# A change to a kernel

A Trainium2 kernel in raw Bass. Each change is traced through the code before it is run; then its result is given, and at the end why.

## The inputs

From the reference program:

~~~python
kernel_name = 'mk_adaln_d1_jaxref_r4_1b4b87'
~~~

The reference program's inputs, by name, type and shape:

~~~text
L0_attn_x: float32 [8, 512, 512]
L0_attn_Wk: float32 [512, 512]
L0_attn_Wv: float32 [512, 512]
L0_attn_Wr: float32 [512, 512]
L0_attn_Wo: float32 [512, 512]
L0_attn_time_decay: float32 [16, 32]
L0_attn_time_first: float32 [16, 32]
L0_ffn_w_gate_up: float32 [4096, 512]
L0_ffn_w_proj: float32 [512, 2048]
L0_c: float32 [8, 512]
L0_wmod: float32 [512, 3072]
~~~

## The kernel

This version passes the check below. Parts that the changes do not touch are left out, as marked.

~~~python
import math
from contextlib import ExitStack
import concourse.bass as bass
from concourse import mybir
F32 = mybir.dt.float32
F32R = mybir.dt.float32r
BF16 = mybir.dt.bfloat16
ALU = mybir.AluOpType
ACT = mybir.ActivationFunctionType
P = 128
B = 8
T = 512
D = 512
HID = 2048
KD = D // P
TT = T // P
GROUP = 64
NJ = HID // P
N_GU = KD * (2 * HID // 512)
N_PIECES = N_GU + NJ
HOLD_A, HOLD_B = 24, 5
PPB = N_PIECES // B
LN_EPS = 1e-5
DEN_EPS = 1e-6
W_MIN, W_MAX = math.exp(-10.0), math.exp(10.0)
RMS_EPS = 2.0 ** -23
SCALE_MIN = 1.0011717677116394e-08
TERNARY_EDGE = 257.0 / 512.0
SA, CA, GA, SB, CB, GB = range(6)
COL_SA, COL_CA, COL_SB, COL_CB = (4 * n for n in range(4))
def piece_gu(k, h):
    return k * (2 * HID // 512) + h // 512, h % 512
def attn_ffn_block(nc, x, w_attn, pieces, c_t, wmod, decay_in, first_in, out):
    gates_dram = nc.dram_tensor("gates_scratch", (2, B, D), F32, kind="Internal").ap()
    x2_dram = nc.dram_tensor("x2_scratch", (B, T, D), F32, kind="Internal").ap()
    x_v = x.rearrange("b (t p) d -> b p t d", p=P)
    x2_v = x2_dram.rearrange("b (t p) d -> b p t d", p=P)
    out_v = out.rearrange("b (t p) d -> b p t d", p=P)
    w_attn_v = w_attn.rearrange("w (k p) n -> w p k n", p=P)
    wmod_v = wmod.rearrange("(k p) (m n) -> m p k n", p=P, n=D)
    with ExitStack() as ctx:
        def sem(name):
            return ctx.enter_context(nc.semaphore(name))
        def keep(name, shape, dt, stack=ctx):
            return stack.enter_context(nc.sbuf_tensor(name, shape, dt))
        bank = [ctx.enter_context(nc.psum_tensor(f"bank{n}", [P, 512], F32)) for n in range(8)]
        with ExitStack() as early:
            keep("gap0", [P, 12, 512], F32, early)
            gates = keep("gates", [P, 2, 512], F32, early)
            gate_signs = keep("gate_signs", [P, 2, 512], F32, early)
            mod_rows = keep("mod_rows", [P, 4, 512], F32, early)
            keep("gap1", [P, 4, 512], F32, early)
            wmod_sb = keep("wmod_sb", [P, 6, KD, 512], F32, early)
        wq = keep("wq", [P, N_PIECES, 512], F32R)
        xn = keep("xn", [P, TT, D], F32)
        h_t = keep("h_t", [P, KD, T], F32)
        rw = [keep(f"rw{n}", [P, KD, T], F32) for n in range(2)]
        xres = keep("xres", [P, TT, D], F32)
        mod_cols = keep("mod_cols", [P, 16, B], F32)
        ident = keep("ident", [P, P], F32)
        group_mean = keep("group_mean", [P, P], BF16)
        ones = keep("ones", [P, 4], F32)
        minus_half = keep("minus_half", [P, TT], F32)
        decay = keep("decay", [P, KD], F32)
        first = keep("first", [P, KD], F32)
        c_cols = keep("c_cols", [P, KD, B], F32)
        c_silu = keep("c_silu", [P, KD, B], F32)
        ln_st = keep("ln_st", [P, TT, 6], F32)
        ln_mv = keep("ln_mv", [P, 5, TT], F32)
        ln_mean = keep("ln_mean", [P, TT], F32)
        ln_ve = keep("ln_ve", [P, TT], F32)
        rstd = keep("rstd", [P, TT], F32)
        ms = keep("ms", [P, TT], F32)
        inv = keep("inv", [P, TT], F32)
# ... lines 75 to 90 left out
        ga_rows = keep("ga_rows", [P, D], F32, phase1)
# ... lines 92 to 100 left out
        gb_rows = keep("gb_rows", [P, D], F32, phase2)
        phase2.close()
        x2 = [h_t, rw[0]]
        yt2 = xres
        cols_in = sem("cols_in")
        c_in = sem("c_in")
        x0_in = [sem(f"x0_in{t}") for t in range(TT)]
        wmod_chunk_in = [[sem(f"wmod_in{m}_{k}") for k in range(KD)] for m in (SA, CA)]
        wmod_in = {m: sem(f"wmod_in{m}") for m in (SB, CB, GA, GB)}
        wa_in = [sem(f"wa_in{n}") for n in range(4)]
        raw_in = [sem(f"raw_in{n}") for n in range(2)]
        xn_in = sem("xn_in")
        xres_in = sem("xres_in")
        gates_out = sem("gates_out")
        ga_in = sem("ga_in")
        x2_out = sem("x2_out")
        x2_in = sem("x2_in")
        gb_in = sem("gb_in")
        out_out = sem("out_out")
        consts = sem("consts")
        ident_zero = sem("ident_zero")
        mean_zero = sem("mean_zero")
        silu_c = sem("silu_c")
        decay1 = sem("decay1")
        decay_ready = sem("decay_ready")
        mod_filled = sem("mod_filled")
        mod_read = sem("mod_read")
        gate_step = sem("gate_step")
        ln_stats = sem("ln_stats")
        ln_step = sem("ln_step")
        ln_var = sem("ln_var")
        ln_rstd = sem("ln_rstd")
        xn_ready = sem("xn_ready")
        t1_filled = sem("t1_filled")
# ... lines 135 to 147 left out
        y_filled = sem("y_filled")
        y_read = sem("y_read")
# ... lines 150 to 174 left out
        KVR_BANKS = [(0, 1, 2), (4, 5, 6)]
        WO_BANKS = (2, 0, 1, 2)
        WO_BANKS_END = (7, 4, 5, 6)
        T1_BANKS = (4, 5, 6, 7)
        MEAN_BANK = 3
        def batches(eng, one):
            one(0, 0, True, False)
            with eng.Fori(0, B // 2 - 1) as pair:
                one(pair * 2 + 1, 1, False, False)
                one(pair * 2 + 2, 0, False, False)
            one(B - 1, 1, False, True)
        def at(i):
            return bass.ds(i, 1)
        PER_BATCH = NJ + 3
        def slot_chunk(i, j, is_first, is_last):
            before = 1 if (j >= 2 or is_first) else 0
            if not is_last:
                before += (j > 11) + (j > 13)
            return i * PER_BATCH + (1 + j + before)
        def slot_ssq(i):
            return i * PER_BATCH + 3
        def slot_rows(i, half):
            return i * PER_BATCH + (14 if half == 0 else 17)
        SLOT_SSQ_END = B * PER_BATCH + 1 - 2
        block = ctx.enter_context(nc.Block())
        @block.sync
        def _(sp):
            sp.dma_start(c_cols[:], c_t).then_inc(c_in, 16)
            def load_wmod_chunks(m, chunks):
                for k in chunks:
                    sp.dma_start(wmod_sb[:, m, k], wmod_v[m, :, k]).then_inc(wmod_chunk_in[m][k], 16)
            load_wmod_chunks(SA, (0, 1))
            for t in range(TT):
# ... lines 208 to 215 left out
            for q in range(2):
                sp.dma_start(raw[:, q], pieces[q]).then_inc(raw_in[q], 16)
            def rows_of(rows, i):
                return rows[i] if isinstance(i, int) else rows[at(i)].rearrange("a p t d -> p (a t) d")
            def tile_of(rows, i, t):
                return rows[i, :, t] if isinstance(i, int) else rows[at(i), :, t].rearrange("a p d -> p (a d)")
            def gate_of(g, i):
                row = gates_dram[g, i:i + 1, :] if isinstance(i, int) else gates_dram[g, at(i), :]
                return row.broadcast_to([P, D])
            def load_later(n):
                if n < 4:
                    m = (SB, CB, GA, GB)[n]
                    sp.dma_start(wmod_sb[:, m], wmod_v[m]).then_inc(wmod_in[m], 16)
                elif n == 4:
                    sp.dma_start(wa[:, 3], w_attn_v[3]).then_inc(wa_in[3], 16)
                else:
                    sp.dma_start(xres[:], x_v[0]).then_inc(xres_in, 16)
            def load_pieces(i, is_first, is_last):
                for n in range(PPB):
                    if is_last and n + 2 >= PPB:
                        break
                    sp.wait_ge(sign_ready, i * PPB + n + 1)
                    if isinstance(i, int):
                        src = pieces[i * PPB + n + 2]
                    else:
                        src = pieces[at(i * PPB + (n + 2))].rearrange("a p n -> p (a n)")
                    sp.dma_start(raw[:, n % 2], src).then_inc(raw_in[n % 2], 16)
                    if is_first:
                        load_later(n)
            def store_x2(i):
                for t in range(TT):
                    sp.wait_ge(x2_ready, i * TT + t + 1)
                    sp.dma_start(tile_of(x2_v, i, t), xres[:, t]).then_inc(x2_out, 16)
            def attention(i, parity, is_first, is_last):
                if not is_last:
                    sp.wait_ge(t1_filled, (i + 1) * KD)
                    sp.dma_start(xn[:], rows_of(x_v, i + 1)).then_inc(xn_in, 16)
                load_pieces(i, is_first, is_last)
                if is_first:
                    sp.wait_ge(gate_step, 4)
                    sp.dma_start(gates_dram.rearrange("g b d -> b g d"),
                                 gates[0:B]).then_inc(gates_out, 16)
                    sp.wait_ge(gates_out, 16)
                    sp.dma_start(ga_rows[:], gate_of(0, 0)).then_inc(ga_in, 16)
                    return
                if is_last:
                    sp.wait_ge(y_filled, (B - 1) * TT + 1)
                    sp.dma_start(x2[0][:], x2_v[0]).then_inc(x2_in, 16)
                store_x2(i - 1)
                sp.wait_ge(x2_out, i * TT * 16)
                sp.dma_start(xres[:], rows_of(x_v, i)).then_inc(xres_in, 16)
                sp.wait_ge(y_read, (i + 1) * TT)
                sp.dma_start(ga_rows[:], gate_of(0, i)).then_inc(ga_in, 16)
            batches(sp, attention)
            store_x2(B - 1)
            sp.wait_ge(x2_out, B * TT * 16)
            sp.wait_ge(wq_ready, N_PIECES)
            sp.dma_start(gb_rows[:], gate_of(1, 0)).then_inc(gb_in, 16)
            def store_out(i, parity):
                for t in range(TT):
                    sp.wait_ge(out_ready, i * TT + t + 1)
                    sp.dma_start(tile_of(out_v, i, t), x2[parity][:, t]).then_inc(out_out, 16)
            def ffn(i, parity, is_first, is_last):
                if not is_first:
                    sp.wait_ge(out_read, i * TT)
                    sp.dma_start(gb_rows[:], gate_of(1, i)).then_inc(gb_in, 16)
                    store_out(i - 1, 1 - parity)
                    if not is_last:
                        sp.wait_ge(out_out, i * TT * 16)
                if not is_last:
                    sp.dma_start(x2[1 - parity][:], rows_of(x2_v, i + 1)).then_inc(x2_in, 16)
            batches(sp, ffn)
            store_out(B - 1, 1)
            sp.wait_ge(out_out, B * TT * 16)
        @block.tensor
        def _(pe):
            def modulation(m, into, filled):
                if m not in (SA, CA):
                    pe.wait_ge(wmod_in[m], 16)
                for k in range(KD):
                    if m in (SA, CA):
                        pe.wait_ge(wmod_chunk_in[m][k], 16)
                    mm = nc.tensor.matmul(bank[into][0:B, :], c_silu[:, k, :], wmod_sb[:, m, k, :],
                                          start=(k == 0), stop=(k == KD - 1))
                mm.then_inc(filled, 1)
            def mod_columns(row, into):
                for c in range(2 * KD):
                    mm = nc.tensor.transpose(bank[into][:, c * B:(c + 1) * B],
                                             mod_rows[0:B, row + c // KD, (c % KD) * P:(c % KD + 1) * P],
                                             ident[0:B, 0:B])
                mm.then_inc(mod_filled, 1)
            def transpose_rows(k, into):
                for t in range(TT):
                    mm = nc.tensor.transpose(bank[into][:, t * P:(t + 1) * P], xn[:, t, k * P:(k + 1) * P], ident[:])
                return mm
            def rows_1(chunks=range(KD)):
                for k in chunks:
                    transpose_rows(k, T1_BANKS[k]).then_inc(t1_filled, 1)
            def mean_of_groups(i, n):
                pe.wait_ge(abs_ready, i * PPB + n + 1)
                if not (isinstance(i, int) and i == 0 and n == 0):
                    pe.wait_ge(mean_read, i * PPB + n)
                nc.tensor.matmul(bank[MEAN_BANK][:], group_mean[:], q_abs[:, n % 2, :],
                                 start=True, stop=True).then_inc(mean_filled, 1)
            def project_out(i, parity, t, banks=WO_BANKS):
                for k in range(KD):
                    mm = nc.tensor.matmul(bank[banks[t]][:], rw[parity][:, k, t * P:(t + 1) * P], wa[:, 3, k, :],
                                          start=(k == 0), stop=(k == KD - 1))
                mm.then_inc(y_filled, 1)
            def attention(i, parity, is_first, is_last):
                for c in range(KD):
# ... lines 327 to 329 left out
                    for w in range(3):
                        if is_first and c == 0 and w == 0:
                            pe.wait_ge(mod_read, 3)
                        if is_first and c == 0:
                            pe.wait_ge(wa_in[w], 16)
                        if c == 0 and not is_first:
                            pe.wait_ge(y_read, (i - 1) * TT + w + 2)
                        for k in range(KD):
                            if c == 0 and w == 0:
                                pe.wait_ge(ht_ready, i * KD + k + 1)
                            mm = nc.tensor.matmul(bank[KVR_BANKS[c % 2][w]][:], wa[:, w, k, c * P:(c + 1) * P],
                                                  h_t[:, k, :], start=(k == 0), stop=(k == KD - 1))
                        mm.then_inc(kvr_filled, 1)
                        tile = 3 * c + w
                        if tile % 2 == 1:
                            mean_of_groups(i, tile // 2)
                pe.wait_ge(kv_read, i * KD + 3)
                pe.wait_ge(er_ready, i * KD + 3)
                if is_first:
                    modulation(SB, WO_BANKS[0], y_filled)
                    modulation(CB, WO_BANKS[1], y_filled)
                    modulation(GA, WO_BANKS[2], y_filled)
                    pe.wait_ge(y_read, 2)
                    pe.wait_ge(mean_read, PPB)
                    mod_columns(2, MEAN_BANK)
                    pe.wait_ge(kv_read, (i + 1) * KD)
                    pe.wait_ge(er_ready, (i + 1) * KD)
                    pe.wait_ge(xn_ready, (i + 2) * TT)
                    rows_1()
                    pe.wait_ge(y_read, 1)
                    modulation(GB, WO_BANKS[3], y_filled)
                    pe.wait_ge(mod_read, 4)
                    pe.wait_ge(wa_in[3], 16)
                    return
                pe.wait_ge(rw_ready, i * KD)
                if is_last:
                    project_out(i - 1, 1 - parity, 0, WO_BANKS_END)
                    pe.wait_ge(kv_read, (i + 1) * KD)
# ... lines 368 to 377 left out
                project_out(i - 1, 1 - parity, 2)
                pe.wait_ge(y_read, i * TT + 1)
                project_out(i - 1, 1 - parity, 3)
            def hold_clock(count):
                for _ in range(count):
                    nc.tensor.matmul(bank[MEAN_BANK][:, 0:P], group_mean[:], group_mean[:], start=True, stop=True)
            pe.wait_ge(consts, 5)
            hold_clock(HOLD_A)
            pe.wait_ge(silu_c, 1)
            modulation(SA, 0, mod_filled)
            modulation(CA, 1, mod_filled)
            pe.wait_ge(xn_ready, TT)
            rows_1((0, 1))
            pe.wait_ge(mod_read, 2)
            mod_columns(0, 2)
            rows_1((2, 3))
# ... lines 394 to 438 left out
            def ffn(i, parity, is_first, is_last):
                if is_first:
                    pe.wait_ge(wq_ready, N_PIECES)
                pe.wait_ge(pair_read, 2 if is_first else slot_rows(i - 1, 1) + 1)
                for j in range(NJ):
                    s = slot_chunk(i, j, is_first, is_last)
                    sp_ = (parity + slot_chunk(0, j, is_first, is_last)) % 2
                    up(s, sp_, parity, j)
                    if j >= 2:
                        if j == 2 and is_first:
                            pe.wait_ge(y_read, (B + 1) * TT)
                        if j == 2 and not is_first:
                            pe.wait_ge(out_read, i * TT)
                        down(i, j - 2)
                    elif not is_first:
                        down(i - 1, NJ - 2 + j)
                    if j == 1 and not is_first:
                        sum_squares(i - 1, slot_ssq(i), (parity + 3) % 2, 1 - parity)
                    if not is_last and j in (11, 13):
                        half = (j - 11) // 2
                        if half == 0:
                            pe.wait_ge(xn_ready, (B + 2 + i) * TT)
                        wait_pair(slot_rows(i, half))
                        rows_2(slot_rows(i, half), (parity + (14, 17)[half]) % 2, half)
# ... lines 463 to 482 left out
        def _(act):
            def modulate(b, k):
                act.wait_ge(t1_filled, b * KD + k + 1)
                nc.scalar.activation(h_t[:, k, :], bank[T1_BANKS[k]][:], ACT.Identity,
                                     scale=mod_col(COL_CA + k, b), bias=mod_col(COL_SA + k, b)
                                     ).then_inc(ht_ready, 1)
            def abs_and_sign(i, n):
                act.wait_ge(raw_in[n % 2], (i * (PPB // 2) + n // 2 + 1) * 16)
                if not (isinstance(i, int) and i == 0 and n < 2):
                    act.wait_ge(wq_ready, i * PPB + n - 1)
                nc.scalar.activation(q_abs[:, n % 2, :], raw[:, n % 2, :], ACT.Abs).then_inc(abs_ready, 1)
                nc.scalar.activation(q_sign[:, n % 2, :], raw[:, n % 2, :], ACT.Sign).then_inc(sign_ready, 1)
            act.wait_ge(c_in, 16)
            nc.scalar.activation(c_silu[:], c_cols[:], ACT.Silu).then_inc(silu_c, 1)
            act.wait_ge(cols_in, 32)
            nc.scalar.activation(decay[:], decay[:], ACT.Exp).then_inc(decay1, 1)
            nc.scalar.activation(first[:], first[:], ACT.Exp).then_inc(decay_ready, 1)
            act.wait_ge(decay1, 1)
            nc.scalar.activation(decay[:], decay[:], ACT.Exp, scale=-1.0).then_inc(decay_ready, 1)
            act.wait_ge(mod_read, 3)
            for k in range(KD):
                modulate(0, k)
            abs_and_sign(0, 0)
            def attention(i, parity, is_first, is_last):
                for c in range(KD):
                    for w in range(3):
                        if w == 0:
                            act.wait_ge(kvr_filled, i * 12 + 3 * c + 1)
                            if not (is_first and c < 2):
                                act.wait_ge(kv_read, i * KD + c - 1)
                            nc.scalar.activation(kw[:, c % 2, :], bank[KVR_BANKS[c % 2][0]][:],
                                                 ACT.Exp).then_inc(exp_ready, 1)
                        if w == 2:
                            act.wait_ge(kvr_filled, i * 12 + 3 * c + 3)
                            if not (is_first and c < 2):
                                act.wait_ge(prod_done, i * KD + c - 1)
                            nc.scalar.activation(er[:, c % 2, :], bank[KVR_BANKS[c % 2][2]][:], ACT.Exp,
                                                 scale=-1.0).then_inc(er_ready, 1)
                        tile = 3 * c + w
                        if tile % 2 == 1:
                            n = tile // 2
                            act.wait_ge(mean_filled, i * PPB + n + 1)
                            if not (is_first and n == 0):
                                act.wait_ge(scale_ready, i * PPB + n)
                            nc.scalar.activation(q_mean[:], bank[MEAN_BANK][:], ACT.Copy).then_inc(mean_read, 1)
                            if n + 1 < PPB:
                                abs_and_sign(i, n + 1)
                            elif not is_last:
                                abs_and_sign(i + 1, 0)
                if not is_last:
                    for k in range(KD):
                        modulate(i + 1, k)
# ... lines 535 to 543 left out
            def ffn(i, parity, is_first, is_last):
                for j in range(NJ):
                    s = slot_chunk(i, j, is_first, is_last)
                    sp_ = (parity + slot_chunk(0, j, is_first, is_last)) % 2
                    act.wait_ge(pair_filled, s + 1)
                    nc.scalar.activation(sg[:, j % 2, :], bank[2 * sp_][:], ACT.Silu).then_inc(silu_ready, 1)
                    act.wait_ge(pair_read, s + 1)
                    wait_hid_used(act, i, j, is_first)
                    nc.scalar.activation(hid_s[:, j % 2, 0, :], hid[:, j % 2, :], ACT.Copy).then_inc(hi_ready, 1)
                    if j == 0:
                        nc.scalar.activation(ssq[:, parity, :], hid[:, 0, :], ACT.Square).then_inc(sq_ready, 1)
                    else:
                        if j == 1 and not is_first:
                            act.wait_ge(ssq_ready, i * (NJ - 1))
                        if j >= 3:
                            act.wait_ge(ssq_ready, i * (NJ - 1) + j - 2)
                        nc.scalar.activation(hid_sq[:, j % 2, :], hid[:, j % 2, :], ACT.Square).then_inc(sq_ready, 1)
                    if not is_last and j in (11, 13):
                        rows_hi(i + 1, (j - 11) // 2, 1 - parity)
            batches(act, ffn)
        @block.vector
        def _(dve):
            nc.vector.memset(minus_half[:], -0.5).then_inc(consts, 1)
            nc.vector.memset(ones[:], 1.0).then_inc(consts, 1)
            nc.vector.memset(group_mean[:], 0.0).then_inc(mean_zero, 1)
            dve.wait_ge(mean_zero, 1)
            nc.vector.memset(group_mean[0:GROUP, 0:GROUP], 1.0 / GROUP).then_inc(consts, 1)
            nc.vector.memset(group_mean[GROUP:P, GROUP:P], 1.0 / GROUP).then_inc(consts, 1)
            def take_part(row, into, filled, count, read):
                dve.wait_ge(filled, count)
                nc.vector.tensor_scalar(mod_rows[0:B, row, :], bank[into][0:B, :], float(row % 2), None,
                                        ALU.add).then_inc(read, 1)
            def take_columns(col, into, count):
                dve.wait_ge(mod_filled, count)
                nc.vector.tensor_copy(mod_cols[:, col:col + 2 * KD, :].rearrange("p c b -> p (c b)"),
                                      bank[into][:, 0:2 * KD * B]).then_inc(mod_read, 1)
            def stats(b, rows):
                for t in range(TT):
                    if isinstance(b, int) and b == 0:
                        dve.wait_ge(x0_in[t], 16)
                    nc.vector.bn_stats(ln_st[:, t, :], rows[:, t, :]).then_inc(ln_stats, 1)
                mean_e, m2_e, mean_o, m2_o = (ln_st[:, :, n] for n in (1, 2, 4, 5))
                dve.wait_ge(ln_stats, (b + 1) * TT)
                nc.vector.tensor_tensor(ln_mv[:, 0, :], mean_e, mean_o, ALU.add).then_inc(ln_step, 1)
                nc.vector.tensor_tensor(ln_mv[:, 1, :], mean_e, mean_o, ALU.subtract).then_inc(ln_step, 1)
                nc.vector.tensor_tensor(ln_mv[:, 2, :], m2_e, m2_o, ALU.add).then_inc(ln_step, 1)
                dve.wait_ge(ln_step, b * 6 + 3)
                nc.vector.tensor_scalar(ln_mean[:], ln_mv[:, 0, :], 0.5, None, ALU.mult).then_inc(ln_step, 1)
                nc.vector.scalar_tensor_tensor(out=ln_mv[:, 3, :], in0=ln_mv[:, 1, :], scalar=0.25,
                                               in1=ln_mv[:, 1, :], op0=ALU.mult, op1=ALU.mult).then_inc(ln_step, 1)
                nc.vector.tensor_scalar(ln_mv[:, 4, :], ln_mv[:, 2, :], 1.0 / D, LN_EPS,
                                        ALU.mult, ALU.add).then_inc(ln_step, 1)
                dve.wait_ge(ln_step, b * 6 + 6)
                nc.vector.tensor_tensor(ln_ve[:], ln_mv[:, 3, :], ln_mv[:, 4, :], ALU.add).then_inc(ln_var, 1)
            def normalize(b, rows):
                dve.wait_ge(ln_rstd, b + 1)
                for t in range(TT):
                    nc.vector.tensor_scalar(xn[:, t, :], rows[:, t, :], ln_mean[:, t:t + 1], rstd[:, t:t + 1],
                                            ALU.subtract, ALU.mult).then_inc(xn_ready, 1)
            stats(0, xn)
            normalize(0, xn)
            take_part(0, 0, mod_filled, 1, mod_read)
            take_part(1, 1, mod_filled, 2, mod_read)
            take_columns(COL_SA, 2, 3)
            dve.wait_ge(decay_ready, 2)
            def clip(i, c):
                dve.wait_ge(exp_ready, i * KD + c + 1)
                nc.vector.tensor_scalar(kw[:, c % 2, :], kw[:, c % 2, :], W_MIN, W_MAX,
                                        ALU.max, ALU.min).then_inc(clip_done, 1)
            def recur(i, c):
                n = i * KD + c + 1
                dve.wait_ge(clip_done, n)
                nc.vector.tensor_tensor(kw[:, c % 2, 0:1], kw[:, c % 2, 0:1], first[:, c:c + 1],
                                        ALU.mult).then_inc(first_done, 1)
                dve.wait_ge(first_done, n)
                nc.vector.tensor_tensor_scan(den[:], decay[:, c:c + 1].to_broadcast([P, T]), kw[:, c % 2, :], 0.0,
                                             ALU.mult, ALU.add).then_inc(den_done, 1)
                dve.wait_ge(kvr_filled, i * 12 + 3 * c + 2)
                nc.vector.tensor_tensor(wv[:], bank[KVR_BANKS[c % 2][1]][:], kw[:, c % 2, :],
                                        ALU.mult).then_inc(kv_read, 1)
                dve.wait_ge(den_done, n)
                nc.vector.tensor_scalar(den[:], den[:], DEN_EPS, None, ALU.add).then_inc(den_eps, 1)
                dve.wait_ge(kv_read, n)
                nc.vector.tensor_tensor_scan(num[:], decay[:, c:c + 1].to_broadcast([P, T]), wv[:], 0.0,
                                             ALU.mult, ALU.add).then_inc(num_done, 1)
            def finish(i, c, parity):
                n = i * KD + c + 1
                dve.wait_ge(er_ready, n)
                dve.wait_ge(den_eps, n)
                nc.vector.scalar_tensor_tensor(out=prod[:], in0=er[:, c % 2, :], scalar=1.0, in1=den[:],
                                               op0=ALU.add, op1=ALU.mult).then_inc(prod_done, 1)
                dve.wait_ge(prod_done, n)
                nc.vector.reciprocal(prod[:], prod[:]).then_inc(rec_done, 1)
                dve.wait_ge(rec_done, n)
                dve.wait_ge(num_done, n)
                nc.vector.tensor_tensor(rw[parity][:, c, :], num[:], prod[:], ALU.mult).then_inc(rw_ready, 1)
            def quantize_abs(i, n, is_first):
                q = i * PPB + n
                a, s, value = q_abs[:, n % 2, :], q_scale[:, n % 2, :], q_val[:, n % 2, :]
                dve.wait_ge(mean_read, q + 1)
                if not (is_first and n < 2):
                    dve.wait_ge(wq_ready, q - 1)
                nc.vector.tensor_scalar(s, q_mean[:], SCALE_MIN, None, ALU.max).then_inc(scale_ready, 1)
                dve.wait_ge(scale_ready, q + 1)
                dve.wait_ge(abs_ready, q + 1)
                nc.vector.tensor_tensor(value, s, a, ALU.subtract).then_inc(rest_ready, 1)
                nc.vector.scalar_tensor_tensor(out=q_mask[:, n % 2, :], in0=s, scalar=TERNARY_EDGE, in1=a,
                                               op0=ALU.mult, op1=ALU.is_lt).then_inc(mask_ready, 1)
                dve.wait_ge(rest_ready, q + 1)
                nc.vector.tensor_tensor(value, a, value, ALU.add).then_inc(value_ready, 1)
            def take_y(i, banks=WO_BANKS, tiles=range(TT)):
                dve.wait_ge(ga_in, (i + 1) * 16)
                for t in tiles:
                    dve.wait_ge(y_filled, (i + 1) * TT + t + 1)
                    if t > 0 or isinstance(i, int) and i > 0:
                        dve.wait_ge(x2_ready, i * TT + t)
                    nc.vector.tensor_tensor(yt1[:], bank[banks[t]][:], ga_rows[:], ALU.mult).then_inc(y_read, 1)
            def attention(i, parity, is_first, is_last):
                for c in range(KD):
                    for w in range(3):
                        if w == 0:
                            if c > 0:
                                finish(i, c - 1, parity)
                            clip(i, c)
                        if w == 1:
                            recur(i, c)
                        tile = 3 * c + w
                        if tile % 2 == 1:
                            quantize_abs(i, tile // 2, is_first)
                        if w == 1 and c == 1 and not is_last:
                            dve.wait_ge(xn_in, (i + 1) * 16)
                            stats(i + 1, xn)
                        if w == 1 and c == 2 and not is_last:
                            normalize(i + 1, xn)
                finish(i, KD - 1, parity)
                if is_first:
                    take_part(2, WO_BANKS[0], y_filled, 1, y_read)
                    take_part(3, WO_BANKS[1], y_filled, 2, y_read)
                    for g in range(2):
                        dve.wait_ge(y_filled, g + 3)
                        nc.vector.tensor_copy(gates[0:B, g, :], bank[WO_BANKS[g + 2]][0:B, :]).then_inc(y_read, 1)
                        if g == 0:
                            take_columns(COL_SB, MEAN_BANK, 4)
                    gate, sign = gates[0:B], gate_signs[0:B]
                    dve.wait_ge(y_read, 4)
                    nc.vector.tensor_scalar(sign, gate, 0.0, 2.0, ALU.is_ge, ALU.mult).then_inc(gate_step, 1)
                    dve.wait_ge(gate_step, 1)
                    nc.vector.tensor_scalar(sign, sign, -1.0, None, ALU.add).then_inc(gate_step, 1)
                    dve.wait_ge(gate_step, 2)
                    nc.vector.tensor_tensor(gate, gate, sign, ALU.mult).then_inc(gate_step, 1)
                    dve.wait_ge(gate_step, 3)
                    nc.vector.scalar_tensor_tensor(out=gate, in0=gate, scalar=0.25, in1=sign,
                                                   op0=ALU.max, op1=ALU.mult).then_inc(gate_step, 1)
                elif not is_last:
                    take_y(i - 1)
            batches(dve, attention)
            take_y(B - 2, WO_BANKS_END, (0,))
            dve.wait_ge(x2_in, 16)
            stats(B, x2[0])
            normalize(B, x2[0])
            take_y(B - 2, WO_BANKS_END, (1, 2, 3))
            def rows_lo(b, half, s, sp_, parity):
# ... lines 706 to 708 left out
                for n in range(2):
                    k = 2 * half + n
                    nc.vector.tensor_scalar(h2f[:, n, :], bank[2 * sp_ + n][:], mod_col(COL_CB + k, b),
                                            mod_col(COL_SB + k, b), ALU.mult, ALU.add).then_inc(h2f_ready, 1)
                for n in range(2):
                    k = 2 * half + n
# ... lines 715 to 737 left out
            def ffn(i, parity, is_first, is_last):
                for j in range(NJ):
                    g = i * NJ + j
                    s = slot_chunk(i, j, is_first, is_last)
                    sp_ = (parity + slot_chunk(0, j, is_first, is_last)) % 2
                    dve.wait_ge(silu_ready, g + 1)
                    if not (is_first and j < 2):
                        dve.wait_ge(sq_ready, g - 1)
                    nc.vector.tensor_tensor(hid[:, j % 2, :], bank[2 * sp_ + 1][:], sg[:, j % 2, :],
                                            ALU.mult).then_inc(pair_read, 1)
                    dve.wait_ge(hi_ready, g + 1)
                    wait_hid_used(dve, i, j, is_first)
                    nc.vector.tensor_tensor(hid_s[:, j % 2, 1, :], hid[:, j % 2, :],
                                            hid_s[:, j % 2, 0, :].bitcast(F32), ALU.subtract).then_inc(lo_ready, 1)
                    if is_first and j < 2:
                        take_y(B - 1, WO_BANKS_END, (2 + j,))
                    if j == 1 and not is_first:
                        take_out(i - 1)
                        mean_square(slot_ssq(i), (parity + 3) % 2)
                    if j == 2 and not is_first:
                        add_residual(i - 1, 1 - parity)
                    if not is_last and j == 8:
                        dve.wait_ge(x2_in, (i + 2) * 16)
                        stats(i + (B + 1), x2[1 - parity])
                    if not is_last and j == 9:
                        normalize(i + (B + 1), x2[1 - parity])
                    if not is_last and j in (11, 13):
                        half = (j - 11) // 2
                        rows_lo(i + 1, half, slot_rows(i, half), (parity + (14, 17)[half]) % 2, 1 - parity)
# ... lines 767 to 799 left out
            def attention(i, parity, is_first, is_last):
                for n in range(PPB):
                    quantize(i, n)
                    if n == 1 and not is_last:
                        root(i + 1)
                if is_last:
                    root(B)
                if not is_first:
                    add_x(i - 1)
# ... lines 809 to 813 left out
            def ffn(i, parity, is_first, is_last):
                for j in range(1, NJ):
                    if j == 2 and not is_first:
                        inverse_rms(i - 1, slot_ssq(i))
                    pool.wait_ge(sq_ready, i * NJ + j + 1)
                    if j > 1:
                        pool.wait_ge(ssq_ready, i * (NJ - 1) + j - 1)
                    nc.gpsimd.tensor_tensor(ssq[:, parity, :], ssq[:, parity, :], hid_sq[:, j % 2, :],
                                            ALU.add).then_inc(ssq_ready, 1)
                    if j == 9 and not is_last:
                        root(i + (B + 1))
            batches(pool, ffn)
            inverse_rms(B - 1, SLOT_SSQ_END)
def kernel(L0_attn_x, L0_attn_Wk, L0_attn_Wv, L0_attn_Wr, L0_attn_Wo, L0_attn_time_decay, L0_attn_time_first,
# ... lines 828 to 845 left out
    args = [nc.dram_tensor(n, a.shape, mybir.dt.from_np(a.dtype), kind="ExternalInput").ap() for n, a in arrays.items()]
    out = nc.dram_tensor("out", (B, T, D), F32, kind="ExternalOutput").ap()
# ... lines 848 to 851 left out
~~~

## The check

Each version is built for the chip and then run in the instruction-level simulator with its race detector on. The run must end, and the outputs must be finite and agree with the reference within bounds. A version can fail by a data race, a semaphore race, a deadlock, NaN or inf, wrong values, a read of memory that it has not written, or a refusal by the build. The simulator fills memory that was never written with NaN and refuses most reads of bytes that still belong to an earlier tile. The race detector takes semaphore waits and drains, with what follows from them, as order. Queue order serves between TensorE's matmuls and transposes, except in the row-tile case below; on another engine it does not order a compute instruction's write after an earlier compute instruction's read, whatever the distance. It also counts as data races, when nothing orders them, two engines on one PSUM bank and 32-partition quadrant, reads included; two matmuls from different row tiles of one tiling mode into one bank and quadrant; and two Pool instructions in which different Q7 cores both read or both write the same 16 partitions, the cores being counted from each operand's start partition. A wait on an engine's compute instruction covers its earlier compute instructions. Most reads of SBUF or PSUM bytes last written under another tensor's name are refused, padding included.

## Change 1, to the kernel above

~~~diff
--- before.py
+++ after.py
@@ -27,11 +27,13 @@
 SCALE_MIN = 1.0011717677116394e-08
 TERNARY_EDGE = 257.0 / 512.0
 SA, CA, GA, SB, CB, GB = range(6)
+SPLIT_PARTS = (GA, GB, SB, CB)
 COL_SA, COL_CA, COL_SB, COL_CB = (4 * n for n in range(4))
 def piece_gu(k, h):
     return k * (2 * HID // 512) + h // 512, h % 512
 def attn_ffn_block(nc, x, w_attn, pieces, c_t, wmod, decay_in, first_in, out):
-    gates_dram = nc.dram_tensor("gates_scratch", (2, B, D), F32, kind="Internal").ap()
+    gates_dram = nc.dram_tensor("gates_scratch", (2 * KD * B, P), F32, kind="Internal").ap()
+    gates_v = gates_dram.rearrange("(g k b) f -> g b k f", g=2, k=KD)
     x2_dram = nc.dram_tensor("x2_scratch", (B, T, D), F32, kind="Internal").ap()
     x_v = x.rearrange("b (t p) d -> b p t d", p=P)
     x2_v = x2_dram.rearrange("b (t p) d -> b p t d", p=P)
@@ -45,12 +47,14 @@
             return stack.enter_context(nc.sbuf_tensor(name, shape, dt))
         bank = [ctx.enter_context(nc.psum_tensor(f"bank{n}", [P, 512], F32)) for n in range(8)]
         with ExitStack() as early:
-            keep("gap0", [P, 12, 512], F32, early)
-            gates = keep("gates", [P, 2, 512], F32, early)
-            gate_signs = keep("gate_signs", [P, 2, 512], F32, early)
+            keep("batch0_pieces", [P, PPB, 512], F32, early)
+            wmod_hi = keep("wmod_hi", [P, 3, KD, 512], F32R, early)
             mod_rows = keep("mod_rows", [P, 4, 512], F32, early)
-            keep("gap1", [P, 4, 512], F32, early)
+            keep("gap", [P, 2, 512], F32, early)
             wmod_sb = keep("wmod_sb", [P, 6, KD, 512], F32, early)
+        with ExitStack() as early:
+            keep("before_wmod", [P, N_PIECES // 2, 512], F32, early)
+            wmod_lo = keep("wmod_lo", [P, 6, KD, 512], F32R, early)
         wq = keep("wq", [P, N_PIECES, 512], F32R)
         xn = keep("xn", [P, TT, D], F32)
         h_t = keep("h_t", [P, KD, T], F32)
@@ -65,6 +69,10 @@
         first = keep("first", [P, KD], F32)
         c_cols = keep("c_cols", [P, KD, B], F32)
         c_silu = keep("c_silu", [P, KD, B], F32)
+        c_split = keep("c_split", [P, KD, 2 * B], F32R)
+        gate_cols = keep("gate_cols", [P, 2 * KD, B], F32)
+        gate_signs = keep("gate_signs", [P, 2 * KD, B], F32)
+        gate_rows = keep("gate_rows", [2 * KD * B, P], F32)
         ln_st = keep("ln_st", [P, TT, 6], F32)
         ln_mv = keep("ln_mv", [P, 5, TT], F32)
         ln_mean = keep("ln_mean", [P, TT], F32)
@@ -106,7 +114,7 @@
         c_in = sem("c_in")
         x0_in = [sem(f"x0_in{t}") for t in range(TT)]
         wmod_chunk_in = [[sem(f"wmod_in{m}_{k}") for k in range(KD)] for m in (SA, CA)]
-        wmod_in = {m: sem(f"wmod_in{m}") for m in (SB, CB, GA, GB)}
+        wmod_in = {m: sem(f"wmod_in{m}") for m in SPLIT_PARTS}
         wa_in = [sem(f"wa_in{n}") for n in range(4)]
         raw_in = [sem(f"raw_in{n}") for n in range(2)]
         xn_in = sem("xn_in")
@@ -121,10 +129,15 @@
         ident_zero = sem("ident_zero")
         mean_zero = sem("mean_zero")
         silu_c = sem("silu_c")
+        c_hi = sem("c_hi")
+        c_lo = sem("c_lo")
+        wmod_hi_ready = sem("wmod_hi_ready")
+        wmod_lo_ready = sem("wmod_lo_ready")
         decay1 = sem("decay1")
         decay_ready = sem("decay_ready")
         mod_filled = sem("mod_filled")
         mod_read = sem("mod_read")
+        join_step = sem("join_step")
         gate_step = sem("gate_step")
         ln_stats = sem("ln_stats")
         ln_step = sem("ln_step")
@@ -183,6 +196,9 @@
                 one(pair * 2 + 1, 1, False, False)
                 one(pair * 2 + 2, 0, False, False)
             one(B - 1, 1, False, True)
+        SPLIT_HI_AT = ((1, 1), (2, 1), (3, 0), (3, 1))
+        SPLIT_LO_AT = ((1, 2), (2, 2), (3, 1), (3, 2))
+        GATE_COL, SHIFT_COL, TURN_COL = (n * 2 * KD * 2 * B for n in range(3))
         def at(i):
             return bass.ds(i, 1)
         PER_BATCH = NJ + 3
@@ -220,11 +236,13 @@
             def tile_of(rows, i, t):
                 return rows[i, :, t] if isinstance(i, int) else rows[at(i), :, t].rearrange("a p d -> p (a d)")
             def gate_of(g, i):
-                row = gates_dram[g, i:i + 1, :] if isinstance(i, int) else gates_dram[g, at(i), :]
-                return row.broadcast_to([P, D])
+                row = gates_v[g, i:i + 1] if isinstance(i, int) else gates_v[g, at(i)]
+                return row.broadcast_to([P, KD, P])
+            def by_chunk(rows):
+                return rows[:].rearrange("p (k f) -> p k f", k=KD)
             def load_later(n):
                 if n < 4:
-                    m = (SB, CB, GA, GB)[n]
+                    m = SPLIT_PARTS[n]
                     sp.dma_start(wmod_sb[:, m], wmod_v[m]).then_inc(wmod_in[m], 16)
                 elif n == 4:
                     sp.dma_start(wa[:, 3], w_attn_v[3]).then_inc(wa_in[3], 16)
@@ -252,11 +270,10 @@
                     sp.dma_start(xn[:], rows_of(x_v, i + 1)).then_inc(xn_in, 16)
                 load_pieces(i, is_first, is_last)
                 if is_first:
-                    sp.wait_ge(gate_step, 4)
-                    sp.dma_start(gates_dram.rearrange("g b d -> b g d"),
-                                 gates[0:B]).then_inc(gates_out, 16)
+                    sp.wait_ge(mod_read, 6)
+                    sp.dma_start(gates_dram, gate_rows[:]).then_inc(gates_out, 16)
                     sp.wait_ge(gates_out, 16)
-                    sp.dma_start(ga_rows[:], gate_of(0, 0)).then_inc(ga_in, 16)
+                    sp.dma_start(by_chunk(ga_rows), gate_of(0, 0)).then_inc(ga_in, 16)
                     return
                 if is_last:
                     sp.wait_ge(y_filled, (B - 1) * TT + 1)
@@ -265,12 +282,12 @@
                 sp.wait_ge(x2_out, i * TT * 16)
                 sp.dma_start(xres[:], rows_of(x_v, i)).then_inc(xres_in, 16)
                 sp.wait_ge(y_read, (i + 1) * TT)
-                sp.dma_start(ga_rows[:], gate_of(0, i)).then_inc(ga_in, 16)
+                sp.dma_start(by_chunk(ga_rows), gate_of(0, i)).then_inc(ga_in, 16)
             batches(sp, attention)
             store_x2(B - 1)
             sp.wait_ge(x2_out, B * TT * 16)
             sp.wait_ge(wq_ready, N_PIECES)
-            sp.dma_start(gb_rows[:], gate_of(1, 0)).then_inc(gb_in, 16)
+            sp.dma_start(by_chunk(gb_rows), gate_of(1, 0)).then_inc(gb_in, 16)
             def store_out(i, parity):
                 for t in range(TT):
                     sp.wait_ge(out_ready, i * TT + t + 1)
@@ -278,7 +295,7 @@
             def ffn(i, parity, is_first, is_last):
                 if not is_first:
                     sp.wait_ge(out_read, i * TT)
-                    sp.dma_start(gb_rows[:], gate_of(1, i)).then_inc(gb_in, 16)
+                    sp.dma_start(by_chunk(gb_rows), gate_of(1, i)).then_inc(gb_in, 16)
                     store_out(i - 1, 1 - parity)
                     if not is_last:
                         sp.wait_ge(out_out, i * TT * 16)
@@ -290,14 +307,27 @@
         @block.tensor
         def _(pe):
             def modulation(m, into, filled):
-                if m not in (SA, CA):
-                    pe.wait_ge(wmod_in[m], 16)
                 for k in range(KD):
-                    if m in (SA, CA):
-                        pe.wait_ge(wmod_chunk_in[m][k], 16)
+                    pe.wait_ge(wmod_chunk_in[m][k], 16)
                     mm = nc.tensor.matmul(bank[into][0:B, :], c_silu[:, k, :], wmod_sb[:, m, k, :],
                                           start=(k == 0), stop=(k == KD - 1))
                 mm.then_inc(filled, 1)
+            def modulation_split(n, into):
+                m = SPLIT_PARTS[n]
+                pe.wait_ge(wmod_hi_ready, n + 1)
+                pe.wait_ge(wmod_lo_ready, n + 1)
+                for k in range(KD):
+                    for part, w in enumerate((wmod_hi[:, n % 3, k, :], wmod_lo[:, m, k, :])):
+                        mm = nc.tensor.matmul(bank[into][0:2 * B, :], c_split[:, k, :], w,
+                                              start=(k == 0 and part == 0), stop=(k == KD - 1 and part == 1))
+                mm.then_inc(y_filled, 1)
+            def split_columns(row, col):
+                for c in range(2 * KD):
+                    at_col = col + c * 2 * B
+                    mm = nc.tensor.transpose(bank[MEAN_BANK][:, at_col:at_col + 2 * B],
+                                             mod_rows[0:2 * B, row + c // KD, (c % KD) * P:(c % KD + 1) * P],
+                                             ident[0:2 * B, 0:2 * B])
+                mm.then_inc(mod_filled, 1)
             def mod_columns(row, into):
                 for c in range(2 * KD):
                     mm = nc.tensor.transpose(bank[into][:, c * B:(c + 1) * B],
@@ -343,22 +373,29 @@
                         tile = 3 * c + w
                         if tile % 2 == 1:
                             mean_of_groups(i, tile // 2)
+                        if is_first and (c, w) == (2, 0):
+                            modulation_split(0, 7)
+                        if is_first and (c, w) == (3, 0):
+                            pe.wait_ge(y_read, 1)
+                            modulation_split(1, 7)
                 pe.wait_ge(kv_read, i * KD + 3)
                 pe.wait_ge(er_ready, i * KD + 3)
                 if is_first:
-                    modulation(SB, WO_BANKS[0], y_filled)
-                    modulation(CB, WO_BANKS[1], y_filled)
-                    modulation(GA, WO_BANKS[2], y_filled)
+                    modulation_split(2, 2)
+                    modulation_split(3, 0)
                     pe.wait_ge(y_read, 2)
                     pe.wait_ge(mean_read, PPB)
-                    mod_columns(2, MEAN_BANK)
+                    split_columns(0, GATE_COL)
                     pe.wait_ge(kv_read, (i + 1) * KD)
                     pe.wait_ge(er_ready, (i + 1) * KD)
                     pe.wait_ge(xn_ready, (i + 2) * TT)
                     rows_1()
-                    pe.wait_ge(y_read, 1)
-                    modulation(GB, WO_BANKS[3], y_filled)
-                    pe.wait_ge(mod_read, 4)
+                    pe.wait_ge(y_read, 4)
+                    split_columns(2, SHIFT_COL)
+                    pe.wait_ge(gate_step, 5)
+                    nc.tensor.transpose(bank[MEAN_BANK][0:2 * KD * B, TURN_COL:TURN_COL + P],
+                                        gate_cols[:].rearrange("p c b -> p (c b)"), ident[:]).then_inc(mod_filled, 1)
+                    pe.wait_ge(mod_read, 6)
                     pe.wait_ge(wa_in[3], 16)
                     return
                 pe.wait_ge(rw_ready, i * KD)
@@ -384,6 +421,7 @@
             pe.wait_ge(consts, 5)
             hold_clock(HOLD_A)
             pe.wait_ge(silu_c, 1)
+            pe.wait_ge(c_lo, 1)
             modulation(SA, 0, mod_filled)
             modulation(CA, 1, mod_filled)
             pe.wait_ge(xn_ready, TT)
@@ -494,6 +532,8 @@
                 nc.scalar.activation(q_sign[:, n % 2, :], raw[:, n % 2, :], ACT.Sign).then_inc(sign_ready, 1)
             act.wait_ge(c_in, 16)
             nc.scalar.activation(c_silu[:], c_cols[:], ACT.Silu).then_inc(silu_c, 1)
+            act.wait_ge(silu_c, 1)
+            nc.scalar.activation(c_split[:, :, 0:B], c_silu[:], ACT.Copy).then_inc(c_hi, 1)
             act.wait_ge(cols_in, 32)
             nc.scalar.activation(decay[:], decay[:], ACT.Exp).then_inc(decay1, 1)
             nc.scalar.activation(first[:], first[:], ACT.Exp).then_inc(decay_ready, 1)
@@ -503,9 +543,17 @@
             for k in range(KD):
                 modulate(0, k)
             abs_and_sign(0, 0)
+            def split_hi(n):
+                act.wait_ge(wmod_in[SPLIT_PARTS[n]], 16)
+                if n == 3:
+                    act.wait_ge(y_filled, 1)
+                nc.scalar.activation(wmod_hi[:, n % 3], wmod_sb[:, SPLIT_PARTS[n]],
+                                     ACT.Copy).then_inc(wmod_hi_ready, 1)
             def attention(i, parity, is_first, is_last):
                 for c in range(KD):
                     for w in range(3):
+                        if is_first and (c, w) in SPLIT_HI_AT:
+                            split_hi(SPLIT_HI_AT.index((c, w)))
                         if w == 0:
                             act.wait_ge(kvr_filled, i * 12 + 3 * c + 1)
                             if not (is_first and c < 2):
@@ -569,10 +617,24 @@
             dve.wait_ge(mean_zero, 1)
             nc.vector.memset(group_mean[0:GROUP, 0:GROUP], 1.0 / GROUP).then_inc(consts, 1)
             nc.vector.memset(group_mean[GROUP:P, GROUP:P], 1.0 / GROUP).then_inc(consts, 1)
-            def take_part(row, into, filled, count, read):
-                dve.wait_ge(filled, count)
+            def take_part(row, into, count):
+                dve.wait_ge(mod_filled, count)
                 nc.vector.tensor_scalar(mod_rows[0:B, row, :], bank[into][0:B, :], float(row % 2), None,
-                                        ALU.add).then_inc(read, 1)
+                                        ALU.add).then_inc(mod_read, 1)
+            def split_lo(n):
+                m = SPLIT_PARTS[n]
+                dve.wait_ge(wmod_hi_ready, n + 1)
+                nc.vector.tensor_tensor(wmod_lo[:, m], wmod_sb[:, m], wmod_hi[:, n % 3].bitcast(F32),
+                                        ALU.subtract).then_inc(wmod_lo_ready, 1)
+            def take_split(n, into):
+                dve.wait_ge(y_filled, n + 1)
+                nc.vector.tensor_copy(mod_rows[0:2 * B, n, :], bank[into][0:2 * B, :]).then_inc(y_read, 1)
+            def join(out, col, count, done):
+                dve.wait_ge(mod_filled, count)
+                cols = bank[MEAN_BANK][:, col:col + 4 * KD * B].rearrange("p (c s b) -> p s c b", s=2, b=B)
+                nc.vector.tensor_copy(out, cols[:, 1]).then_inc(join_step, 1)
+                dve.wait_ge(join_step, count - 3)
+                nc.vector.tensor_tensor(out, cols[:, 0], out, ALU.add).then_inc(done, 1)
             def take_columns(col, into, count):
                 dve.wait_ge(mod_filled, count)
                 nc.vector.tensor_copy(mod_cols[:, col:col + 2 * KD, :].rearrange("p c b -> p (c b)"),
@@ -600,10 +662,13 @@
                 for t in range(TT):
                     nc.vector.tensor_scalar(xn[:, t, :], rows[:, t, :], ln_mean[:, t:t + 1], rstd[:, t:t + 1],
                                             ALU.subtract, ALU.mult).then_inc(xn_ready, 1)
+            dve.wait_ge(c_hi, 1)
+            nc.vector.tensor_tensor(c_split[:, :, B:2 * B], c_silu[:], c_split[:, :, 0:B].bitcast(F32),
+                                    ALU.subtract).then_inc(c_lo, 1)
             stats(0, xn)
             normalize(0, xn)
-            take_part(0, 0, mod_filled, 1, mod_read)
-            take_part(1, 1, mod_filled, 2, mod_read)
+            take_part(0, 0, 1)
+            take_part(1, 1, 2)
             take_columns(COL_SA, 2, 3)
             dve.wait_ge(decay_ready, 2)
             def clip(i, c):
@@ -670,31 +735,40 @@
                         tile = 3 * c + w
                         if tile % 2 == 1:
                             quantize_abs(i, tile // 2, is_first)
+                        if is_first and (c, w) in SPLIT_LO_AT:
+                            split_lo(SPLIT_LO_AT.index((c, w)))
+                        if is_first and (c, w) in ((2, 2), (3, 2)):
+                            take_split(c - 2, 7)
                         if w == 1 and c == 1 and not is_last:
                             dve.wait_ge(xn_in, (i + 1) * 16)
                             stats(i + 1, xn)
                         if w == 1 and c == 2 and not is_last:
                             normalize(i + 1, xn)
+                if is_first:
+                    take_split(2, 2)
+                    take_split(3, 0)
+                    join(gate_cols[:], GATE_COL, 4, gate_step)
+                    gate, sign = gate_cols[:], gate_signs[:]
+                    dve.wait_ge(gate_step, 1)
+                    nc.vector.tensor_scalar(sign, gate, 0.0, 2.0, ALU.is_ge, ALU.mult).then_inc(gate_step, 1)
+                    dve.wait_ge(gate_step, 2)
+                    nc.vector.tensor_scalar(sign, sign, -1.0, None, ALU.add).then_inc(gate_step, 1)
+                    dve.wait_ge(gate_step, 3)
+                    nc.vector.tensor_tensor(gate, gate, sign, ALU.mult).then_inc(gate_step, 1)
+                    dve.wait_ge(gate_step, 4)
+                    nc.vector.scalar_tensor_tensor(out=gate, in0=gate, scalar=0.25, in1=sign,
+                                                   op0=ALU.max, op1=ALU.mult).then_inc(gate_step, 1)
+                    join(mod_cols[:, COL_SB:COL_SB + 2 * KD, :], SHIFT_COL, 5, mod_read)
+                    dve.wait_ge(mod_read, 4)
+                    scales = mod_cols[:, COL_CB:COL_CB + KD, :]
+                    nc.vector.tensor_scalar(scales, scales, 1.0, None, ALU.add).then_inc(mod_read, 1)
+                    dve.wait_ge(mod_filled, 6)
+                    nc.vector.tensor_copy(gate_rows[:], bank[MEAN_BANK][0:2 * KD * B, TURN_COL:TURN_COL + P]
+                                          ).then_inc(mod_read, 1)
                 finish(i, KD - 1, parity)
                 if is_first:
-                    take_part(2, WO_BANKS[0], y_filled, 1, y_read)
-                    take_part(3, WO_BANKS[1], y_filled, 2, y_read)
-                    for g in range(2):
-                        dve.wait_ge(y_filled, g + 3)
-                        nc.vector.tensor_copy(gates[0:B, g, :], bank[WO_BANKS[g + 2]][0:B, :]).then_inc(y_read, 1)
-                        if g == 0:
-                            take_columns(COL_SB, MEAN_BANK, 4)
-                    gate, sign = gates[0:B], gate_signs[0:B]
-                    dve.wait_ge(y_read, 4)
-                    nc.vector.tensor_scalar(sign, gate, 0.0, 2.0, ALU.is_ge, ALU.mult).then_inc(gate_step, 1)
-                    dve.wait_ge(gate_step, 1)
-                    nc.vector.tensor_scalar(sign, sign, -1.0, None, ALU.add).then_inc(gate_step, 1)
-                    dve.wait_ge(gate_step, 2)
-                    nc.vector.tensor_tensor(gate, gate, sign, ALU.mult).then_inc(gate_step, 1)
-                    dve.wait_ge(gate_step, 3)
-                    nc.vector.scalar_tensor_tensor(out=gate, in0=gate, scalar=0.25, in1=sign,
-                                                   op0=ALU.max, op1=ALU.mult).then_inc(gate_step, 1)
-                elif not is_last:
+                    return
+                if not is_last:
                     take_y(i - 1)
             batches(dve, attention)
             take_y(B - 2, WO_BANKS_END, (0,))
~~~

### Trace

1. Hunks in order.
- Constants: adds `SPLIT_PARTS = (GA, GB, SB, CB)`; `gates_dram` becomes (64, 128) with view `gates_v`.
- Early allocations: `wmod_hi` [P,3,KD,512] F32R; a second scope places `wmod_lo` [P,6,KD,512] F32R after 24 rows of padding.
- New tiles `c_split`, `gate_cols`, `gate_signs`, `gate_rows`; new semaphores `c_hi`, `c_lo`, `wmod_hi_ready`, `wmod_lo_ready`, `join_step`.
- `SPLIT_HI_AT`, `SPLIT_LO_AT`; `GATE_COL, SHIFT_COL, TURN_COL` = 0, 128, 256 in bank 3.
- SP: `gate_of` reads `gates_v`, `by_chunk` destinations, load order GA, GB, SB, CB, gate store waits `mod_read >= 6`.
- PE: `modulation_split` into banks 7, 7, 2, 0; `split_columns` twice and one transpose into bank 3; waits on `c_lo`, `gate_step`, `mod_read`.
- ACT: `c_split` high half, `split_hi`.
- DVE: `c_split` low half, `split_lo`, `take_split`, `join`, and the gate block, which now stands before `finish(i, KD - 1, parity)`.

2. Layout, in 2 KiB rows from the common base. N_GU = 4·8 = 32, N_PIECES = 48, PPB = 6. `batch0_pieces` takes rows 0–5, `wmod_hi` 6–17, `mod_rows` 18–21, `gap` 22–23, `wmod_sb` 24–47. `wmod_lo` begins at row 24, so `wmod_lo[:, m]` lies exactly on `wmod_sb[:, m]`. `split_lo` therefore works in place across two names: it reads `wmod_sb[:, m]` (last written by the DMA under that name) and writes `wmod_lo[:, m]`, which only PE reads afterwards. ACT's read of `wmod_sb[:, m]` precedes it through `wmod_hi_ready >= n + 1`. Each read finds bytes last written under its own name. `quantize`, which overwrites these rows as `wq`, is left out.

3. `c_split`: ACT writes columns 0:B after `silu_c >= 1`; DVE waits `c_hi >= 1` and writes B:2B; PE waits `c_lo >= 1` before any use. The three accesses form a chain.

4. Is slot 0 of `wmod_hi` reused too early? `split_hi(3)` writes slot 3 % 3 = 0. It waits `y_filled >= 1`, the increment of the last matmul of `modulation_split(0, 7)`, and that matmul came after `wmod_lo_ready >= 1`, so DVE's read of the slot is covered as well.

5. Can the split chain stall inside the loop? `split_hi(0)` at ACT (1,1) needs `wmod_in[GA]`, issued at n = 0 of `load_pieces` after `sign_ready >= 1`. `split_hi(1)` at (2,1) needs GB, issued at n = 1. `split_hi(2)` at (3,0) needs SB, issued at n = 2 after `sign_ready >= 3`, which ACT gives at tile 3, position (1,0). `split_hi(3)` needs CB, issued at n = 3 after `sign_ready >= 4`, given at tile 5. SP's earlier wait `t1_filled >= 4` is met by the prologue. PE at (2,0) waits `wmod_lo_ready >= 1`; DVE gives it at (1,2) after `quantize_abs(0, 2)`, whose `mean_read >= 3` follows PE's tile 5. PE at (3,0) waits `y_read >= 1` and `wmod_lo_ready >= 2`, both given by DVE at (2,2), which needs only PE work up to tile 7. All of these resolve.

6. Bank 7 was last read by ACT's `modulate(0, 3)`; PE waited `ht_ready >= 4` at c = 0, w = 0. The second fill waits `y_read >= 1`. Banks 2 and 0 are filled after `kv_read >= 3` and `er_ready >= 3`, which cover the chunk-2 reads of banks 0–2. `rows_1()` rewrites bank 7 after `y_read >= 2`.

7. Bank 3 counts. `mod_filled`: 1, 2, 3 in the prologue, 4 from `split_columns(0, GATE_COL)`, 5 from `split_columns(2, SHIFT_COL)`, 6 from the last transpose. `mod_read`: 3 in the prologue, 4 from the second `join`, 5 from the scales, 6 from the `gate_rows` copy. `gate_step`: 1 from the first `join`, 2 to 5 from the four gate steps. Every waited value is produced once.

8. Does PE write bank 3 while DVE reads it? The first `join` reads `bank[MEAN_BANK]` columns 0:128 on all 128 partitions, in two instructions, after `mod_filled >= 4`, incrementing `join_step` and `gate_step`. `split_columns(2, SHIFT_COL)` writes columns 128:256 of the same bank on all partitions. The PE waits between the two `split_columns` calls are `kv_read >= 4`, `er_ready >= 4`, `xn_ready >= 8` and `y_read >= 4`. In DVE order, `xn_ready` 8 comes from `normalize` at (2,1), `kv_read` 4 from `recur` at (3,1), and `y_read` 4 from `take_split(3, 0)`, the instruction just before the first `join`. `er_ready` 4 is ACT's (3,2) activation, which depends on no DVE work after the loop. None of these follows the `join` reads. `pe.wait_ge(gate_step, 5)` would cover them, but it stands after `split_columns(2, SHIFT_COL)`. The Trainium skill, "PSUM — Partial Sum Buffer", states that two engines on one bank and quadrant collide even at disjoint columns, and the check counts such a pair as a data race. The earlier version had one `mod_columns(2, MEAN_BANK)` in this phase and one reader behind it, so it never had this pair. The eight transposes of the second `split_columns` are unordered against both reads of the first `join`.

9. The last transpose into bank 3 has a similar gap. It waits `gate_step >= 5`, which covers DVE up to the `scalar_tensor_tensor` gate step. The second `join` comes after that step in DVE order, waits only `mod_filled >= 5`, and reads columns 128:256 while PE may write columns 256:384 on partitions 0–63. This is a second unordered pair, met later than step 8.

10. Do the tails deadlock? ACT's `modulate(1, k)` needs `t1_filled`, from `rows_1()`, whose waits DVE and ACT satisfy earlier. PE's `mod_read >= 6` is given before `finish(0, 3)`, with `mod_filled` 5 and 6 depending on no later DVE step. No cycle appears. Batch 1's first `mean_of_groups` follows `mod_read >= 6`, so bank 3 is free then.

11. Values. `gate_cols` index c is g·KD + k; transposing "p (c b)" gives rows (g k b), matching `gates_v`. Rows 0 and 1 of `mod_rows` hold GA and GB, rows 2 and 3 SB and CB; the +1 lands on `COL_CB`. The hi/lo products sum to the full product.

12. Legality. `join`'s `tensor_tensor` has one PSUM input. The F32R matmul has 16 output partitions and 512 columns. `row.broadcast_to([P, KD, P])` starts from a [1, KD, P] view. Whether the builder accepts the in-place write under an F32R alias, the Trainium skill does not say.

13. Weighing. Steps 2 to 7 and 10 to 11 close. Step 8 leaves PE's writes of `split_columns(2, SHIFT_COL)` and DVE's first `join` reads on bank 3 without any semaphore path, whatever the schedule; step 9 repeats the pattern. A refusal at build remains a smaller, unsupported possibility. The forecast is a PSUM bank conflict on bank 3 at the end of batch 0, reported as a data race.

Verdict before the run: it fails with a data race (chance of passing: 6 in 100).

### Result

The version failed with a data race.

~~~text
PsumBankConflict: PSUM bank conflict (core 0): PE WRITE(bank3) and the earlier DVE READ(bank3) both use PSUM bank 3, partitions 0-31, and nothing orders them: the earlier instruction is DVE instruction #105 and engine PE is only synchronized with DVE instructions through #104.
Prior Instruction I-4490 : DVE TensorCopy wait:S[mod_filled]>=4 out=[dt.float32@gate_cols_set:[[64, 128], [1, 64]]] in=[dt.float32@bank3_set+8:[[512, 128], [16, 8], [1, 8]]]  update:S[join_step]++1
Current Instruction I-715 :  PE Matmult wait:S[y_read]>=4 out=[dt.float32@bank3_set+128:[[512, 128], [1, 16]]] in=[dt.float32@ident_set:[[128, 16], [1, 16]], dt.float32@mod_rows_set+1024:[[2048, 16], [1, 128]]] start_tensor_calc=True stop_tensor_calc=True is_transpose=True tile_size=(32, 128) tile_position=(0, 0) 
~~~

## Trying a fix

Step 8 found this fault: DVE #105 is the first `join` copy reading bank 3, and PE, at `y_read >= 4`, is synchronized only through #104, `take_split(3, 0)`. A repair can supply a PE wait after each `join`'s last read, step 9's pair included.

~~~diff
--- before.py
+++ after.py
@@ -392,6 +392,8 @@
                     rows_1()
                     pe.wait_ge(y_read, 4)
+                    pe.wait_ge(gate_step, 1)
                     split_columns(2, SHIFT_COL)
                     pe.wait_ge(gate_step, 5)
+                    pe.wait_ge(mod_read, 4)
                     nc.tensor.transpose(bank[MEAN_BANK][0:2 * KD * B, TURN_COL:TURN_COL + P],
                                         gate_cols[:].rearrange("p c b -> p (c b)"), ident[:]).then_inc(mod_filled, 1)
~~~

`gate_step` 1 and `mod_read` 4 come from the last read of the first and second `join`, so both PE writes now follow DVE's reads of bank 3. The first `join` needs only `mod_filled` 4 and the second only `mod_filled` 5, both given before the respective new wait, so no cycle arises. The main remaining risk is a fault hidden behind this one, such as batch 1 overwriting `wmod_hi` through left-out `quantize` lines, or the values of the split products. Chance of passing: 87 in 100.

The patched version passed the check.

The pass confirms that the two waits order both pairs on bank 3 and end without deadlock in the simulator; the patched version was not run on a chip. The patch cures the fault. It gives up the overlap of the `SHIFT_COL` transposes with the first `join`, and of the last transpose with the second. The kept `gate_step` 5 wait is now implied by `mod_read` 4. Neither added wait was tested alone.

## Why change 1 failed

The Trainium skill, "PSUM — Partial Sum Buffer", states that two engines on one bank and quadrant collide at disjoint columns too and that colliding reads mostly return wrong data, so a run on the chip could go wrong whenever the two overlap in time. Before the change, PE filled bank 3 once in this phase, with `mod_columns(2, MEAN_BANK)`, and `take_columns` read it behind `mod_filled`; PE's next write into the bank, in batch 1, came after `pe.wait_ge(mod_read, 4)`, which that read gives.

The trace in hindsight. Step 8 decided the case, and it holds. The build raised no objection to the in-place F32R alias left open in step 12, and the patched version keeps that alias, which settles the doubt for the simulator check. Step 9's second pair was not reached in the failing run, and the `mod_read` 4 wait orders it in the patched version. Step 2 left the `wq` overwrite by the left-out `quantize` unchecked; the patched version passed with it in place.

To carry over. When a change packs several PE results into different column ranges of one PSUM bank, check that waits and drains, with what follows from them, order each PE write and each other engine's access to that bank and quadrant, one way or the other: for example, the write waits, directly or through another engine's waits, on an increment given by the access or by a later compute instruction of its engine, or the access waits in the same way for the write. Otherwise give each result its own bank or quadrant; disjoint columns do not separate the accesses.
